# A change to a kernel

A Trainium2 kernel in raw Bass for eight cores. Each change is traced through the code before it is run; then its result is given, and at the end why.

## The inputs

From the reference program:

~~~python
kernel_name = 'mk_prb_d1_jaxref_4096_1995b4'
~~~

The reference program's inputs, by name, type and shape, before any split over the cores:

~~~text
L0_attn_x: float32 [1, 8192, 4096]
L0_attn_Wq: float32 [4096, 4096]
L0_attn_bq: float32 [4096]
L0_attn_Wk: float32 [4096, 4096]
L0_attn_bk: float32 [4096]
L0_attn_Wv: float32 [4096, 4096]
L0_attn_bv: float32 [4096]
L0_attn_bias_weight: float32 [16, 3]
L0_ffn_weight: float32 [4096, 4096]
~~~

## The kernel

This version passes the check below. Parts that the changes do not touch are left out, as marked.

~~~python
import contextlib
import math
import numpy as np
import ml_dtypes
import concourse.bass as bass
import concourse.mybir as mybir
F32 = mybir.dt.float32
BF16 = mybir.dt.bfloat16
A = mybir.AluOpType
AX = mybir.AxisListType.X
ACT = mybir.ActivationFunctionType
BF = ml_dtypes.bfloat16
L = 8192
DM = 4096
FS = 512
HD = 256
NM = 16
KCH = 32
NG = 8
NS = 16
MCN = 64
EPS = 1e-5
MAGIC = 12582912.0
KB = 1024
LA = 2
WSLOT = 12
TM = 3
# ... lines 28 to 57 left out
def build():
# ... lines 59 to 66 left out
    d_wf = nc.dram_tensor("wf", [DM, DM], F32, kind="ExternalInput").ap()
# ... lines 68 to 79 left out
    d_rows = nc.dram_tensor("rows_scr", [3, L], F32, kind="Internal").ap()
# ... lines 81 to 84 left out
    def at(name, shape, dtype, off):
        end = off + int(np.prod(shape[1:])) * mybir.dt.size(dtype)
        assert end <= ARENA_PP, (name, end)
        return nc.alloc_sbuf_tensor_at(name, shape, dtype, offset=base + off)
    RA, RB, RC, RD, RE, RF = (0, 32 * KB, 64 * KB + 256, 96 * KB + 256, 128 * KB + 256, 160 * KB + 256)
    RG = RF + 32 * KB
    wkT = at("wkT", [128, KCH, FS], BF16, RA)
    wqT = at("wqT", [128, KCH, FS], BF16, RB)
    wvT = at("wvT", [128, KCH, FS], BF16, RC)
    K_res = at("Kres", [128, 2, L], BF16, RA)
    V_res = at("Vres", [128, MCN, HD + 2], BF16, RB)
    wiT = at("wiT", [128, KCH, FS], BF16, RC)
    xn = [at(f"xn{i}", [128, KCH, 512], BF16, (RD, RE)[i]) for i in range(2)]
    xi = [at(f"xi{i}", [128, KCH, 512], BF16, (RD, RE)[i]) for i in range(2)]
    wqb = [at(f"wqb{i}", [128, 4, 512], BF16, RE + 4 * KB * i) for i in range(8)]
    wkl = [at(f"wkl{i}", [128, 2048], F32, (RE if i < 4 else RB - 32 * KB) + 8 * KB * i) for i in range(8)]
    ring = [at(f"ring{i}", [128, 2048], F32, RF + 8 * KB * i) for i in range(4)]
    ringb = [at(f"ringb{i}", [128, 2048], BF16, RF + 8 * KB * i) for i in range(4)]
    first = [at(f"first{i}", [128, 2048], F32, RC + 8 * KB * i) for i in range(4)]
    firstb = [at(f"firstb{i}", [128, 2048], BF16, RC + 8 * KB * i) for i in range(4)]
    stg = at("stg", [128, 2048], BF16, RG)
# ... lines 106 to 113 stand in the diff
    xs = [at(f"xs{i}", [128, HD], F32, RE + KB * i) for i in range(4)]
    yt = [at(f"yt{i}", [128, FS], F32, RF + 16 * KB + 2 * KB * i) for i in range(4)]
    _pk = [RG + 8 * KB + 256]
    def sb(n, s, d):
        off = _pk[0]
        t = at(n, s, d, off)
        _pk[0] = off + ((int(np.prod(s[1:])) * mybir.dt.size(d) + 31) // 32) * 32
        return t
    bv_bc = sb("bv_bc", [128, FS], F32)
    wfp = sb("wfp", [128, 64], F32)
    ones_f = sb("ones_f", [128, 128], F32)
    wft = sb("wft", [128, 1], F32)
    s_wcol = sb("s_wcol", [128, 1], F32)
    r_wcol = sb("r_wcol", [128, 1], F32)
    rec = sb("rec", [128, 4], F32)
# ... lines 129 to 134 stand in the diff
    sx_all = sb("sx_all", [128, 64], F32)
    rmul = sb("rmul", [128, 64], F32)
    ones_b = sb("ones_b", [128, 128], BF16)
    c_T = sb("c_T", [128, 256], BF16)
    bkT = sb("bkT", [128, 4], F32)
    bqT = sb("bqT", [128, 4], F32)
    bqTb = sb("bqTb", [128, 4], BF16)
    bqe = sb("bqe", [128, 4], F32)
    c_eps = sb("c_eps", [128, 1], F32)
    nmx = sb("nmx", [128, 4, NM], F32)
    nqk = sb("nqk", [128, 2], F32)
    nsr = sb("nsr", [128, 2], F32)
    eb = sb("eb", [128, 1], F32)
    st_bn = sb("st_bn", [128, 48], F32)
    st_mv = sb("st_mv", [128, 8, 2], F32)
# ... lines 150 to 155 stand in the diff
    c_bwT = at("c_bwT", [3, 2], F32, RA + 30 * KB + 768)
    c_A = at("c_A", [2, 64], F32, RA + 31 * KB)
    c_Abf = at("c_Abf", [2, 64], BF16, RA + 31 * KB + 256)
    es = contextlib.ExitStack()
# ... lines 160 to 166 stand in the diff
    s_bqm, s_bqe = sem("BQM"), sem("BQE")
    s_ld = [sem(f"LD{i}") for i in range(4)]
    s_vself, s_aself, s_pself = sem("VSELF"), sem("ASELF"), sem("PSELF")
# ... lines 170 to 178 left out
    s_mean, s_rs = sem("MEANS"), sem("RSTDS")
    s_rowm, s_rowr, s_rowf = sem("MEANROW"), sem("RSTDROW"), sem("RMULROW")
    s_bcm, s_bcr, s_bc2 = sem("MEANBC"), sem("RSTDBC"), sem("FFNBC")
    s_xc, s_sc, s_rm = sem("CENTRED"), sem("SCALED"), sem("RMUL")
    s_fold = sem("FOLD")
# ... lines 184 to 190 stand in the diff
    s_one = sem("VONES")
    s_q2 = [sem(f"Q2LD{i}") for i in range(2)]
    s_sr, s_ex, s_pv, s_ac, s_ae = sem("SCORE"), sem("EXP"), sem("PV"), sem("ACCDONE"), sem("ACCEV")
# ... lines 194 to 206 left out
    tiles = [("tm", 0, g) for g in range(4)]
    tiles += [("wq", 0, g) for g in range(4)]
    tiles += [("wv", 0, g) for g in range(8)]
    tiles += [("tm", m, g) for m in range(1, TM + 1) for g in range(8)]
    def units_of(m):
        if m < 4:
            return range(16 + 5 * (m - 2), 21 + 5 * (m - 2))
        return range(26 + 4 * (m - 4), min(30 + 4 * (m - 4), 4 * NM))
    plan = {}
    for m in range(2, NM):
# ... lines 217 to 226 stand in the diff
    def ring_free(t):
        if t[0] == "tm":
            u = 4 * t[1] + t[2] // 2
            if t[1] >= TM:
                return (s_rg, ranged(u)) if early_range(t[1], t[2] // 2) else (s_bs, 2 * u + t[2] % 2 + 1)
            return (s_xnt[1], u + 1) if t[2] % 2 else (s_tg, 8 * u + 8)
        if t[0] == "fm":
            return s_xc, 8 * (t[1] - TM) + t[2] + 1
# ... lines 235 to 237 left out
    def landed(t):
        if t[0] == "tm" and t[1] == 0 and t[2] >= 4:
# ... lines 240 to 244 left out
    def tm_tile(m, g):
        if m == 0 and g >= 4:
            return first[g - 4], firstb[g - 4]
        n = pos["tm", m, g]
        return ring[n % 4], ringb[n % 4]
# ... lines 250 to 271 stand in the diff
    def ring2_free(t):
        if t[0] == "xi":
            return s_xit, 8 * t[1] + t[2] + 1
        return s_t2, others.index(t) + 1
    flat3 = [("xi", lt, g) for lt in range(1, NS) for g in range(8)]
    pos3 = {t: n for n, t in enumerate(flat3)}
# ... lines 278 to 283 stand in the diff
        return (s_ac, 4 * (s + 1)) if mc == MCN - 1 else (s_pv, 63 * s + mc + 1)
    def tile_src(t):
        kind, m, g = t
        if kind == "fm":
# ... lines 288 to 290 left out
        if kind == "tm":
            r = (4 * m + g // 2) * 128
            return d_x[r:r + 128, (g % 2) * 2048:(g % 2 + 1) * 2048]
        if kind == "wf":
# ... lines 295 to 303 left out
    def sync_prog(e):
        for g in range(4):
            load(e, ("tm", 0, g))
        for g in range(4, 8):
            e.dma_start(out=first[g - 4][:], in_=tile_src(("tm", 0, g))).then_inc(s_tf[g - 4], 16)
# ... lines 309 to 314 left out
        for t in tiles[pos["tm", 1, 0]:]:
# ... lines 316 to 324 left out
        def q_load(s):
            h, lt = divmod(s, NS)
            e.dma_start(out=q2[s % 2][:], in_=d_qscr[h * HD:(h + 1) * HD, lt * 512:(lt + 1) * 512].rearrange(
                "(a p) t -> p a t", p=128)).then_inc(s_q2[s % 2], 16)
        e.wait_ge(s_xc, 8 * (NM - TM))
        e.wait_ge(s_bs, 8 * NM)
# ... lines 331 to 335 left out
        q_load(0)
# ... lines 337 to 340 left out
        for c in range(7):
            v_chunk(0, c)
        for sl in range(4):
# ... lines 344 to 358 stand in the diff
                            e.wait_ge(s_yst[lc], 16 * s)
                        else:
                            e.wait_ge(s_pg, 12 * NM)
                        e.dma_start(out=xs[lc][:], in_=d_xsl[r:r + 128, 0:HD]).then_inc(s_xs[lc], 16)
        for c in range(8):
            i = 15 * MCN + 8 * c + 7
            e.wait_ge(s_sr, i + 1)
# ... lines 366 to 382 left out
        for s in range(NS, 2 * NS):
            lt = s - NS
            e.wait_ge(s_sr, MCN * s)
            if s + 1 < 2 * NS:
                q_load(s + 1)
            for lc in range(4):
                if lt + 1 < NS:
# ... lines 390 to 392 left out
        for lc in range(4):
            e.wait_ge(s_out[lc], 16 * NS)
    def vector_prog(e):
        nv = [0]
        def then_self(inst):
            nv[0] += 1
# ... lines 399 to 404 stand in the diff
        def bilinear():
            e.wait_ge(s_cst, 16 * 7)
            e.wait_ge(s_amm, 1)
            then_self(e.tensor_mul(out=c_A[:], in0=pb[7][0:2, 0:64], in1=c_rc[:]))
            wait_self()
            then_self(e.tensor_add(out=c_A[:], in0=c_A[:], in1=c_dc[:]))
            then_self(e.tensor_copy(out=bqTb[:], in_=bqT[:]))
            wait_self()
            e.tensor_copy(out=c_Abf[:], in_=c_A[:]).then_inc(s_abf, 1)
        def range_half(src, g, last):
            then_self(e.reduce_max(out=mx2[:, g % 2, g // 2:g // 2 + 1], in_=src, axis=AX))
            e.tensor_reduce(out=mn2[:, g % 2, g // 2:g // 2 + 1], in_=src, axis=AX, op=A.min).then_inc(last, 1)
        def moments(m, lc):
            u = 4 * m + lc
            if u:
                e.wait_ge(s_mv, u)
            for h in range(2):
                e.wait_ge(*landed(("tm", m, 2 * lc + h)))
                src = tm_tile(m, 2 * lc + h)[0]
                for i in range(4):
                    j = h * 4 + i
                    inst = e.bn_stats(out=st_bn[:, j * 6:j * 6 + 6], in_=src[:, i * 512:(i + 1) * 512])
                    if i < 3:
                        then_self(inst)
                    else:
                        inst.then_inc(s_bs, 1)
            wait_self()
            e.wait_ge(s_bs, 2 * u + 2)
            if u >= 8:
                e.wait_ge(s_sd, u - 7)
            e.bn_aggr(out=st_mv[:, u % 8, :], in_=st_bn[:]).then_inc(s_mv, 1)
        def means(m, lc):
            u = 4 * m + lc
            e.wait_ge(s_mv, u + 1)
            e.tensor_copy(out=stat[:, m, 1, lc:lc + 1], in_=st_mv[:, u % 8, 0:1]).then_inc(s_mean, 1)
        def rstds(m, lc):
            u = 4 * m + lc
            e.wait_ge(s_sd, u + 1)
            e.reciprocal(out=stat[:, m, 0, lc:lc + 1], in_=st_sd[:, u % 8:u % 8 + 1]).then_inc(s_rs, 1)
        def spread(m, lc):
            if not early_range(m, lc):
                return
            for h in range(2):
                src = tm_tile(m, 2 * lc + h)[0][:]
                then_self(e.reduce_max(out=mx2[:, h, lc:lc + 1], in_=src, axis=AX))
                inst = e.tensor_reduce(out=mn2[:, h, lc:lc + 1], in_=src, axis=AX, op=A.min)
                if h == 0:
                    then_self(inst)
                else:
                    inst.then_inc(s_rg, 1)
            wait_self()
            e.wait_ge(s_rg, ranged(4 * m + lc))
            then_self(e.tensor_max(out=stat[:, m, 2, lc:lc + 1], in0=mx2[:, 0, lc:lc + 1], in1=mx2[:, 1, lc:lc + 1]))
            then_self(e.tensor_tensor(out=stat[:, m, 3, lc:lc + 1], in0=mn2[:, 0, lc:lc + 1],
                                      in1=mn2[:, 1, lc:lc + 1], op=A.min))
        def normed_tokens(m, lc):
            u = 4 * m + lc
            means(m, lc)
            rstds(m, lc)
            e.wait_ge(s_mean, u + 1)
            e.wait_ge(s_rs, u + 1)
            halves = tm_tile(m, 2 * lc), tm_tile(m, 2 * lc + 1)
            for h in range(2):
                if u:
                    e.wait_ge(s_tg, 8 * u - 4 + 4 * h)
                if h:
                    e.wait_ge(s_xnt[0], u + 1)
# ... lines 472 to 482 stand in the diff
        def centre(m, g):
            t = ring[pos["fm", m, g] % 4]
            p, part = g % 2, g // 2
            e.wait_ge(*landed(("fm", m, g)))
            if g == 0:
                e.wait_ge(s_bcm, 16 * (m - TM + 1))
                e.wait_ge(s_pg, 12 * (m - 1))
            e.tensor_tensor(out=xn[m % 2][:, 8 * part:8 * part + 8, 256 * p:256 * p + 256],
                            in0=chunks(t, 256), in1=bc[:, 1:2, 256 * p:256 * p + 256].broadcast_to([128, 8, 256]),
                            op=A.subtract).then_inc(s_xc, 1)
        def scale(m, r):
            n = 12 * m + r
            if r == 0:
# ... lines 496 to 501 stand in the diff
            spread(u // 4, u % 4)
        for lc in range(4):
            moments(0, lc)
            normed_tokens(0, lc)
# ... lines 506 to 511 left out
        def fold_evict(k):
            e.wait_ge(s_fold, k + 1)
# ... lines 514 to 573 stand in the diff
        e.reduce_max(out=nqk[:, 1:2], in_=nmx[:, 2:4, :].rearrange("p a b -> p (a b)"), axis=AX).then_inc(s_nq, 1)
        e.wait_ge(s_nsq, 1)
        then_self(e.tensor_mul(out=eb[:], in0=nsr[:, 0:1], in1=nsr[:, 1:2]))
# ... lines 577 to 579 left out
        def normalise(s):
            h, lt = divmod(s, NS)
            for lc in range(4):
                e.wait_ge(s_ae, 4 * s + lc + 1)
                then_self(e.reciprocal(out=rec[:, lc:lc + 1], in_=accs[:, lc, HD:HD + 1]))
            for lc in range(4):
# ... lines 586 to 589 left out
                e.scalar_tensor_tensor(out=dst, in0=accs[:, lc, 0:HD], scalar=rec[:, lc:lc + 1], in1=dst,
                                       op0=A.mult, op1=A.add).then_inc(s_nrm, 1)
        def stats2_end(s):
            wait_self()
# ... lines 594 to 600 stand in the diff
            then_self(e.tensor_sub(out=tmpa[:], in0=hi, in1=mean))
            then_self(e.tensor_sub(out=tmpb[:], in0=mean, in1=lo))
            wait_self()
            then_self(e.tensor_max(out=tmpa[:], in0=tmpa[:], in1=tmpb[:]))
            wait_self()
            then_self(e.tensor_mul(out=tmpa[:], in0=tmpa[:], in1=rstd))
            wait_self()
            then_self(e.tensor_scalar(out=sx_all[:, cols], in0=tmpa[:], scalar1=1.0 / 127.0, scalar2=1e-8,
                                      op0=A.mult, op1=A.max))
            wait_self()
# ... lines 611 to 616 stand in the diff
        def weight_scale():
            e.wait_ge(s_wfm, 1)
            then_self(e.tensor_scalar_mul(out=s_wcol[:], in0=pb[7][:, 0:1], scalar1=1.0 / (DM * DM)))
            wait_self()
            then_self(e.tensor_scalar_add(out=r_wcol[:], in0=s_wcol[:], scalar1=1e-8))
            wait_self()
            then_self(e.reciprocal(out=r_wcol[:], in_=r_wcol[:]))
            wait_self()
        def wi_group(t, g):
            then_self(e.tensor_scalar(out=t, in0=t, scalar1=r_wcol[:], scalar2=1.0,
                                      op0=A.mult, op1=A.min))
            wait_self()
            then_self(e.tensor_scalar(out=t, in0=t, scalar1=-1.0, scalar2=MAGIC, op0=A.max, op1=A.add))
            wait_self()
            e.tensor_scalar(out=wiT[:, 4 * g:4 * g + 4, :], in0=t, scalar1=MAGIC, scalar2=None,
                            op0=A.subtract).then_inc(s_t2, 1)
        def xi_tile(t, lt, g):
# ... lines 634 to 641 left out
            if lt == 1 and g == 0:
                for c in range(4):
                    e.wait_ge(s_yst[c], 16 * NS)
            if lt >= 2:
                e.wait_ge(s_ff, 4 * (lt - 2) + 2 * p + 2)
            e.tensor_scalar(out=xi[lt % 2][:, 8 * part:8 * part + 8, cols], in0=x_, scalar1=MAGIC, scalar2=MAGIC,
                            op0=A.add, op1=A.subtract).then_inc(s_xit, 1)
        for s in range(NS):
            if s == WSLOT:
                weight_scale()
            for k, t in enumerate(tiles2[s]):
                n = pos2[t]
                src = ring[n % 3][:]
                e.wait_ge(s_l2[n % 3], 16 * (n // 3 + 1))
                if t[0] == "tm":
                    range_half(src, t[2], s_t2)
                elif t[0] == "wf":
                    e.tensor_reduce(out=wfp[:, t[2]:t[2] + 1], in_=src, axis=AX, op=A.add,
                                    apply_absolute_value=True).then_inc(s_t2, 1)
                elif t[0] == "wi":
# ... lines 662 to 672 stand in the diff
        then_self(e.tensor_scalar_mul(out=sx_all[:], in0=sx_all[:], scalar1=s_wcol[:]))
        wait_self()
# ... lines 675 to 678 left out
        def ffn_out(lt, lc):
# ... lines 680 to 682 left out
            e.scalar_tensor_tensor(out=yt[lc][:], in0=pb[7][:], scalar=sx_all[:, n:n + 1], in1=yt[lc][:],
                                   op0=A.mult, op1=A.add).then_inc(s_y, 1)
        for lt in range(NS):
            normalise(NS + lt - 1)
            for lc in range(4):
                if lt + 1 < NS:
# ... lines 689 to 692 left out
    def scalar_prog(e):
        def std(m, lc):
            u = 4 * m + lc
            e.wait_ge(s_mv, u + 1)
            if u >= 8:
                e.wait_ge(s_rs, u - 7)
            e.activation(out=st_sd[:, u % 8:u % 8 + 1], in_=st_mv[:, u % 8, 1:2], func=ACT.Sqrt, bias=c_eps[:]).then_inc(s_sd, 1)
        def evict(m, r):
            n = 12 * m + r
            sl = n % 4
            if m >= TM and r < 8:
                e.wait_ge(s_sc, 8 * (m - TM) + r + 1)
            else:
                e.wait_ge(s_pg, n + 1)
            if m >= TM and r == 8:
                e.wait_ge(s_rs, 4 * m + 4)
            if n >= 4:
                e.wait_ge(s_ob[sl], 16 * (n // 4))
            src = pb[n % 6][:]
            if r < 8:
# ... lines 713 to 721 stand in the diff
                e.activation(out=ob[sl][:], in_=src, func=ACT.Copy,
                             scale=stat[:, m, 0, r - 8:r - 7]).then_inc(s_ev, 1)
            e.wait_ge(s_ev, n + 1)
            if r < 8:
                scr = d_kscr if r < 4 else d_qscr
                dst = scr[(r % 4) * 128:(r % 4 + 1) * 128, m * 512:(m + 1) * 512]
            else:
                dst = d_vscr[m * 512 + (r - 8) * 128:m * 512 + (r - 7) * 128, :]
            e.dma_start(out=dst, in_=ob[sl][:]).then_inc(s_ob[sl], 16)
        def wk_cast(g):
# ... lines 732 to 734 left out
            e.copy(out=wkT[:, 4 * g:4 * g + 4, :], in_=chunks(wkl[g], 512)).then_inc(s_wkc, 1)
        def tr_evict(m, lc):
            for q in range(8):
                t = 8 * (4 * m + lc) + q
                e.wait_ge(s_tg, t + 1)
                e.copy(out=xn[m % 2][:, 4 * q:4 * q + 4, lc * 128:(lc + 1) * 128],
                       in_=pb[tr_bank(m, t)][:].rearrange("p (a b) -> p a b", b=128)).then_inc(s_te, 1)
        for lc in range(4):
            std(0, lc)
            tr_evict(0, lc)
        for g in range(8):
            wk_cast(g)
        for r in range(4):
# ... lines 748 to 768 stand in the diff
        std(2, 1)
        for r in range(4):
            evict(1, r)
        for lc in range(4):
            tr_evict(2, lc)
            evict(1, 4 + 2 * lc)
# ... lines 775 to 790 stand in the diff
                e.wait_ge(s_ac, 4 * s + lc + 1)
                if s:
# ... lines 793 to 795 left out
                e.copy(out=accs[:, lc, :], in_=pb[lc][:, 0:HD + 1]).then_inc(s_ae, 1)
        for i in range(2 * NS * MCN):
            s, mc = divmod(i, MCN)
            e.wait_ge(s_sr, i + 1)
            if i >= 4:
                e.wait_ge(*pv_done(i - 4))
            e.activation(out=expS[i % 4][:], in_=pb[s_bank[i % 3]][:], func=ACT.Exp, bias=eb[:]).then_inc(s_ex, 1)
            if mc == 1 and s:
                acc_evict(s - 1)
        acc_evict(2 * NS - 1)
    def tensor_prog(e):
        e.wait_ge(s_cst, 16 * 7)
        e.matmul(pb[7][0:2, 0:64], c_bwT[:], c_bivf[:], start=True, stop=True).then_inc(s_amm, 1)
        def bias_mm():
            e.wait_ge(s_tdma, 16 * 32)
            e.wait_ge(s_abf, 1)
            for j in range(4):
                inst = e.matmul(pb[7][:, j:j + 1], c_T[:, (j // 2) * 128:(j // 2 + 1) * 128], bqTb[:, j:j + 1],
                                start=True, stop=True)
            inst.then_inc(s_bqm, 1)
        def bank_free(n):
            if n >= 6:
                e.wait_ge(s_ev, n - 5)
                k = n - 6
                m, r = divmod(k, 12)
                if r < 8:
                    e.wait_ge(s_sq, 8 * m + r + 1)
        def proj_group(m, r, w, k):
# ... lines 824 to 831 left out
            return e.matmul(pb[n % 6][:], lhs, rhs, start=(k == 0), stop=(k == KCH - 1))
        def streamed(m, r0, w, ready):
            for r in range(r0, r0 + 4):
                bank_free(12 * m + r)
            for g in range(8):
                ready(g)
                for k in range(4 * g, 4 * g + 4):
                    for r in range(r0, r0 + 4):
                        inst = proj_group(m, r, w, k)
                        if k == KCH - 1:
                            inst.then_inc(s_pg, 1)
        def transpose_group(m, t):
# ... lines 844 to 846 left out
                e.wait_ge(s_xnt[h], u + 1)
            prior = t - len(t_bank[m])
# ... lines 849 to 856 stand in the diff
                f = 4 * (q % 4) + j
                inst = e.matmul(pb[tr_bank(m, t)][:, j * 128:(j + 1) * 128], src[:, f * 128:(f + 1) * 128], c_id[:],
                                start=(j == 0), stop=(j == 3))
            inst.then_inc(s_tg, 1)
        def transpose_unit(m, lc):
            for q in range(8):
                transpose_group(m, 8 * (4 * m + lc) + q)
        def by_group(m, r, w):
            bank_free(12 * m + r)
            for k in range(KCH):
                if m == 1 and r % 2 == 0 and k % 4 == 0:
                    transpose_group(2, 8 * (8 + r // 2 - 2) + k // 4)
                if m >= TM and r == 0 and k % 8 == 0:
                    e.wait_ge(s_xc, 8 * (m - TM) + 2 * (k // 8) + 2)
                inst = proj_group(m, r, w, k)
# ... lines 872 to 885 stand in the diff
                k = 4 * g + kk
                if k >= 4:
                    e.wait_ge(s_fev[k % 2], (k - 4) // 2 + 1)
                if k == 1:
                    e.wait_ge(s_bqe, 1)
                if k == 2:
                    e.wait_ge(s_ev, 3)
                    e.wait_ge(s_sq, 3)
                if k == 3:
                    e.wait_ge(s_ev, 4)
                    e.wait_ge(s_sq, 4)
                for oc in range(4):
                    inst = e.matmul(pb[f_bank[k % 4]][:, oc * 128:(oc + 1) * 128],
# ... lines 899 to 901 left out
                inst.then_inc(s_fold, 1)
        def tokens_ready(m):
            e.wait_ge(s_te, 32 * (m + 1))
        def k_halves(m):
# ... lines 906 to 912 stand in the diff
                for r in range(4):
                    for k in range(KCH):
                        inst = e.matmul(pb[(12 * m + r) % 6][:, cols], wkT[:, k, r * 128:(r + 1) * 128],
                                        xn[m % 2][:, k, cols], start=(hf == 0 and k == 0),
                                        stop=(hf == 1 and k == KCH - 1))
                    if hf == 1:
                        inst.then_inc(s_pg, 1)
        def k_ready0(g):
            e.wait_ge(s_wkc, g + 1)
        def q_ready0(g):
            if g + 2 < 8:
                fold(g + 2)
            for i in range(2):
# ... lines 926 to 933 stand in the diff
                    transpose_unit(0, lc)
                tokens_ready(0)
# ... lines 936 to 939 left out
                streamed(0, 4, wqT, q_ready0)
                norm_mm(0, 0)
                norm_mm(0, 1)
                streamed(0, 8, wvT, v_ready0)
            else:
                if m == 1:
                    k_halves(1)
                elif m == 2:
# ... lines 948 to 956 stand in the diff
                e.wait_ge(s_q2[s % 2], 16 * (s // 2 + 1))
            if s in (0, NS) and mc % 8 == 0:
                e.wait_ge(s_kc[mc // 8], 16 * (s // NS + 1))
            if i == 0:
                e.wait_ge(s_nr, 4 * NM)
            if i == 1:
                e.wait_ge(s_ev, 12 * NM)
            if i >= 3:
                e.wait_ge(s_ex, i - 2)
            for d in range(2):
                inst = e.matmul(pb[s_bank[i % 3]][:], K_res[:, d, mc * 128:(mc + 1) * 128], q2[s % 2][:, d, :],
                                start=(d == 0), stop=(d == 1))
            inst.then_inc(s_sr, 1)
        def pv(i):
            s, mc = divmod(i, MCN)
# ... lines 972 to 974 left out
            if s in (0, NS) and mc % 8 == 0:
                e.wait_ge(s_vc[mc // 8], 16 * (s // NS + 1))
            for lc in range(4):
                if mc == 0 and s:
                    e.wait_ge(s_ae, 4 * (s - 1) + lc + 1)
                inst = e.matmul(pb[lc][:, 0:HD + 1], expS[i % 4][:, lc * 128:(lc + 1) * 128], V_res[:, mc, 0:HD + 1],
                                start=(mc == 0), stop=(mc == MCN - 1))
                if mc == MCN - 1:
                    inst.then_inc(s_ac, 1)
            if mc < MCN - 1:
                inst.then_inc(s_pv, 1)
        def ffn(lt, lc):
# ... lines 987 to 992 left out
            for k in range(KCH):
                inst = e.matmul(pb[7][:], xi[lt % 2][:, k, lc * 128:(lc + 1) * 128], wiT[:, k, :],
                                start=(k == 0), stop=(k == KCH - 1))
            inst.then_inc(s_ff, 1)
# ... lines 997 to 999 left out
        for i in range(NI):
            s, mc = divmod(i, MCN)
            if i == WSLOT * MCN:
                e.wait_ge(s_wfs, 1)
                e.matmul(pb[7][:, 0:1], ones_f[:], wft[:], start=True, stop=True).then_inc(s_wfm, 1)
            if s >= NS and mc % 16 == 0:
                ffn(s - NS, mc // 16)
# ... lines 1007 to 1009 left out
    def gpsimd_prog(e):
        for dst, src in ((c_bwT, d_bwT), (c_bivf, d_bivf), (c_rc, d_rc), (c_dc, d_dc), (bkT, d_bk), (bqT, d_bq),
                         (c_id, d_id)):
            e.dma_start(out=dst[:], in_=src).then_inc(s_cst, 16)
        e.wait_ge(*landed(("tm", 0, 5)))
# ... lines 1015 to 1018 left out
        for g in range(4, 8):
            e.wait_ge(*((s_xnt[1], g // 2 + 1) if g % 2 else (s_tg, 8 * (g // 2) + 8)))
# ... lines 1021 to 1050 stand in the diff
        e.dma_start(out=bv_bc[:], in_=d_bv[0:1, :].partition_broadcast(128)).then_inc(s_bvl, 16)
        e.wait_ge(s_bvl, 16)
        def y0_store(s):
            for lc in range(4):
# ... lines 1055 to 1063 stand in the diff
                        ).then_inc(s_bc2, 16)
        for s in range(NS):
            if s:
                y0_store(s - 1)
# ... lines 1068 to 1077 stand in the diff
            r = lt * 512 + lc * 128
            e.wait_ge(s_nrm, 64 + n + 1)
            e.dma_start(out=d_out[r:r + 128, :], in_=yt[lc][:]).then_inc(s_out[lc], 16)
        def y_bias(lt, lc):
            e.wait_ge(s_yl[lc], 32 * (lt + 1))
# ... lines 1083 to 1088 stand in the diff
            for lc in range(4):
                if lt:
                    out_store(lt - 1, lc)
            for lc in range(4):
                y_bias(lt, lc)
        for lc in range(4):
            out_store(NS - 1, lc)
# ... lines 1096 to 1102 left out
def make_in_maps(inputs, ncore=8):
# ... lines 1104 to 1112 left out
    wf = np.ascontiguousarray(np.asarray(inputs["L0_ffn_weight"], np.float32))
# ... lines 1114 to 1118 left out
    for c in range(ncore):
        sl = slice(FS * c, FS * (c + 1))
        m = dict(
# ... lines 1122 to 1128 left out
            wf=wf,
# ... lines 1130 to 1150 left out
~~~

## The check

Each version is built for the chip and then run in the instruction-level simulator with its race detector on. The run must end, and the outputs must be finite and agree with the reference within bounds. A version can fail by a data race, a semaphore race, a deadlock, NaN or inf, wrong values, a read of memory that it has not written, or a refusal by the build. The simulator fills memory that was never written with NaN and refuses most reads of bytes that still belong to an earlier tile.

## Change 1, to the kernel above

~~~diff
--- before.py
+++ after.py
@@ -106,8 +106,7 @@
     bc = at("bc", [128, 2, 512], F32, RG)
     c_id = at("c_id", [128, 128], BF16, RB + 32 * KB)
     ob = [at(f"ob{i}", [128, 512], BF16, RG + 4 * KB + KB * i) for i in range(4)]
-    sq = [at(f"sq{i}", [128, 512], BF16, RG + 8 * KB + KB * i) for i in range(2)]
-    sqs = [at(f"sqs{i}", [128, 512], BF16, RG + 10 * KB + KB * i) for i in range(2)]
+    sq = [at(f"sq{i}", [128, 512], BF16, RG + 8 * KB + KB * i) for i in range(4)]
     expS = [at(f"expS{i}", [128, 512], BF16, RF + 24 * KB + KB * i) for i in range(4)]
     q2 = [at(f"q2{i}", [128, 2, 512], BF16, RF + 28 * KB + 2 * KB * i) for i in range(2)]
     accs = at("accs", [128, 4, HD + 1], F32, RG + 4 * KB)
@@ -129,6 +128,7 @@
     tmpa = sb("tmpa", [128, 4], F32)
     tmpb = sb("tmpb", [128, 4], F32)
     tmpr = sb("tmpr", [128, 4], F32)
+    frow = [sb(f"frow{i}", [128, 32], F32) for i in range(4)]
     assert _pk[0] <= RG + 12 * KB
     _pk[0] = RG + 12 * KB
     stat = sb("stat", [128, NM, 4, 4], F32)
@@ -150,6 +150,7 @@
     st_sd = sb("st_sd", [128, 8], F32)
     mx2 = sb("mx2", [128, 2, 4], F32)
     mn2 = sb("mn2", [128, 2, 4], F32)
+    prow = sb("prow", [128, 32], F32)
     c_bivf = at("c_bivf", [3, 64], F32, RA + 30 * KB)
     c_rc = at("c_rc", [2, 64], F32, RA + 30 * KB + 256)
     c_dc = at("c_dc", [2, 64], F32, RA + 30 * KB + 512)
@@ -160,7 +161,7 @@
     pb = [es.enter_context(nc.psum_tensor(f"pb{i}", [128, 512], F32)) for i in range(8)]
     s_bank = (6, 4, 5)
     f_bank = (6, 7, 2, 3)
-    t_bank = ((4, 5, 6), (4, 5, 6, 7), (6,))
+    t_bank = ((4, 5, 6), (0, 1), (6,))
     def sem(name):
         return es.enter_context(nc.semaphore(name))
     s_cst, s_abf, s_amm, s_tdma, s_ini = sem("CST"), sem("ABF"), sem("AMM"), sem("TDMA"), sem("INI")
@@ -184,7 +185,8 @@
     s_fev = [sem(f"FOLDEV{i}") for i in range(2)]
     s_pg, s_ev = sem("PROJGROUP"), sem("PROJEV")
     s_ob = [sem(f"OBSTORE{i}") for i in range(4)]
-    s_sq, s_sqs, s_nm, s_nr = sem("SQUARE"), sem("SQSUM"), sem("NORMMM"), sem("NORMRED")
+    s_sq, s_nm, s_nr = sem("SQUARE"), sem("NORMMM"), sem("NORMRED")
+    s_pr, s_fr = sem("PROJROWS"), sem("FFNROWS")
     s_nq, s_nsq, s_eb = sem("NORMMAX"), sem("NORMSQRT"), sem("EXPBIAS")
     s_kc = [sem(f"KCHUNK{i}") for i in range(8)]
     s_vc = [sem(f"VCHUNK{i}") for i in range(8)]
@@ -217,10 +219,11 @@
         tm = [("tm", u // 4, 2 * (u % 4) + h) for u in units_of(m) for h in range(2)] if m < NM - 2 else []
         fm = [("fm", m + 1, g) for g in range(8)] if m + 1 < NM else []
         if m == 2:
-            order = tm[:8] + [t for p in zip(fm, tm[8:]) for t in p] + fm[len(tm) - 8:]
+            order = tm[:8] + fm + tm[8:]
+        elif m == 3:
+            order = tm[:2] + [t for p in zip(fm, tm[2:6]) for t in p] + fm[4:] + tm[6:]
         else:
-            n = min(len(tm), 8)
-            order = [t for p in zip(fm, tm) for t in p] + tm[n:] + fm[n:]
+            order = [t for p in zip(fm, tm[:4]) for t in p] + fm[len(tm[:4]):] + tm[4:]
         plan[m] = order
         tiles += order
     pos = {t: n for n, t in enumerate(tiles)}
@@ -250,22 +253,25 @@
     def wq_tile(g):
         return first[g - 4] if g >= 4 else ring[pos["wq", 0, g] % 4]
     def early_range(m, lc):
-        return m >= 7 and lc < 2
+        return m >= 6 and lc >= 2
     def ranged(u):
         return sum(early_range(v // 4, v % 4) for v in range(u + 1))
+    late = [u for u in range(4 * NM) if not early_range(u // 4, u % 4)]
     tiles2, nwf = [], 0
     for s in range(NS):
-        per = [("tm", s, g) for g in range(8) if not early_range(s, g // 2)]
-        for k in range(3 if s < 7 else 9):
-            if nwf < 64:
-                per.insert(2 * k + 1, ("wf", 0, nwf))
-                nwf += 1
+        n = 3 if s < WSLOT else 2
+        per = [("tm", u // 4, 2 * (u % 4) + h) for u in late[:n] for h in range(2)]
+        late = late[n:]
+        for k in range(min(6, 64 - nwf)):
+            per.insert(2 * k + 1, ("wf", 0, nwf))
+            nwf += 1
         if s == WSLOT:
             per += [("wi", 0, g) for g in range(8)]
         if s > WSLOT:
             per += [("xi", 0, g) for g in range(8) if g // 4 == s - WSLOT - 1]
         tiles2.append(per)
-    assert nwf == 64
+    assert nwf == 64 and not late
+    last_late = {m: max(g for per in tiles2 for k, m_, g in per if k == "tm" and m_ == m) for m in range(NM)}
     flat2 = [t for per in tiles2 for t in per]
     pos2 = {t: n for n, t in enumerate(flat2)}
     others = [t for t in flat2 if t[0] != "xi"]
@@ -278,6 +284,8 @@
     def norm_bank(m, j):
         return 7 if m == 1 else 6 + j % 2
     def tr_bank(m, t):
+        if m == 1 and t >= 48:
+            return 4 + t % 2
         return t_bank[m][t % len(t_bank[m])]
     def pv_done(i):
         s, mc = divmod(i, MCN)
@@ -344,15 +352,16 @@
             e.wait_ge(s_ob[sl], 16 * (3 * 16))
         v_chunk(0, 7)
         for s in range(NS):
-            if s >= 1:
-                e.wait_ge(s_sr, MCN * s)
-            q_load(s + 1)
             for k, t in enumerate(tiles2[s]):
+                if k == 2:
+                    if s >= 1:
+                        e.wait_ge(s_sr, MCN * s)
+                    q_load(s + 1)
                 n = pos2[t]
                 if n >= 3:
                     e.wait_ge(*ring2_free(flat2[n - 3]))
                 e.dma_start(out=ring[n % 3][:], in_=tile_src(t)).then_inc(s_l2[n % 3], 16)
-                if k == 1:
+                if k == 5 or k == len(tiles2[s]) - 1 < 5:
                     for lc in range(4):
                         r = s * 512 + lc * 128
                         if s >= 1:
@@ -399,6 +408,7 @@
             inst.then_inc(s_vself, 1)
         def wait_self():
             e.wait_ge(s_vself, nv[0])
+        e.memset(stat[:].rearrange("p a b c -> p (a b c)"), 0.0)
         e.memset(c_eps[:], EPS)
         e.memset(ones_b[:], 1.0)
         e.memset(c_T[:], 0.0).then_inc(s_ini, 1)
@@ -472,11 +482,6 @@
                 e.tensor_scalar(out=halves[0][1][:] if h else stg[:], in0=halves[h][0][:],
                                 scalar1=stat[:, m, 1, lc:lc + 1], scalar2=stat[:, m, 0, lc:lc + 1],
                                 op0=A.subtract, op1=A.mult).then_inc(s_xnt[h], 1)
-        def norm_sum(m, j):
-            e.wait_ge(s_sq, 8 * m + 2 * j + 2)
-            if 4 * m + j >= 2:
-                e.wait_ge(s_nm, 4 * m + j - 1)
-            e.tensor_tensor(out=sqs[j % 2][:], in0=sq[0][:], in1=sq[1][:], op=A.add).then_inc(s_sqs, 1)
         def norm_max(m, j):
             e.wait_ge(s_nm, 4 * m + j + 1)
             e.reduce_max(out=nmx[:, j, m:m + 1], in_=pb[norm_bank(m, j)][:], axis=AX).then_inc(s_nr, 1)
@@ -496,6 +501,13 @@
                 e.wait_ge(s_bcr, 16 * (m - TM + 1))
             e.wait_ge(s_pg, n + 1)
             e.tensor_tensor(out=pb[n % 6][:], in0=pb[n % 6][:], in1=bc[:, 0, :], op=A.mult).then_inc(s_sc, 1)
+        def proj_rows(m):
+            e.wait_ge(s_mean, min(4 * (m + 2) + 4, 4 * NM))
+            if m > 1:
+                e.wait_ge(s_rs, 4 * (m + 1) + 4)
+                e.wait_ge(s_rowr if m > 2 else s_rowm, 64 * (m - 2) if m > 2 else 64)
+            lo = min(m + 1, NM - 2)
+            e.transpose(out=prow[:], in_=stat[:, lo:lo + 2, :, :].rearrange("p a b c -> p (a b c)")).then_inc(s_pr, 1)
         def unit_stats(u):
             moments(u // 4, u % 4)
             means(u // 4, u % 4)
@@ -514,60 +526,49 @@
             e.tensor_copy(out=wqT[:, k, :], in_=pb[f_bank[k % 4]][:]).then_inc(s_fev[1], 1)
         for g in range(2):
             wq_cast(g)
-        norm_sum(0, 0)
-        norm_sum(0, 1)
         wq_cast(2)
         for g in range(8):
             if g + 3 < 8:
                 wq_cast(g + 3)
             for k in range(4 * g + 1, 4 * g + 4, 2):
                 fold_evict(k)
-        for j in range(2, 4):
-            norm_sum(0, j)
-            norm_max(0, j - 2)
-        for j in range(2, 4):
+        for j in range(2):
             norm_max(0, j)
         for lc in range(4):
             moments(1, lc)
             normed_tokens(1, lc)
-        moments(2, 0)
-        normed_tokens(2, 0)
-        moments(2, 1)
-        norm_sum(1, 0)
-        norm_sum(1, 1)
-        normed_tokens(2, 1)
-        moments(2, 2)
-        normed_tokens(2, 2)
-        norm_max(1, 0)
-        norm_sum(1, 2)
-        moments(2, 3)
-        normed_tokens(2, 3)
-        norm_max(1, 1)
-        norm_sum(1, 3)
+            if lc == 1:
+                norm_max(0, 2)
+                norm_max(0, 3)
+        for lc in range(4):
+            moments(2, lc)
+            if lc > 1:
+                norm_max(1, lc - 2)
+            normed_tokens(2, lc)
+        norm_max(1, 2)
         for lc in range(4):
             unit_stats(4 * TM + lc)
-        norm_max(1, 2)
+        proj_rows(1)
         norm_max(1, 3)
         for m in range(2, NM):
-            for u in range(4 * TM, 4 * TM + 4) if m == 2 else units_of(m - 1) if m < NM - 1 else ():
-                rstds(u // 4, u % 4)
             todo = plan[m]
-            for r in range(8):
-                for t in todo[r * len(todo) // 8:(r + 1) * len(todo) // 8]:
+            for r in range(12):
+                for t in todo[r * len(todo) // 12:(r + 1) * len(todo) // 12]:
                     if t[0] == "fm":
                         centre(t[1], t[2])
                     elif t[2] % 2:
                         unit_stats(4 * t[1] + t[2] // 2)
-                if m >= TM:
+                if m >= TM and r < 8:
                     scale(m, r)
-                if m >= TM and r in (1, 2):
-                    norm_max(m - 1, r + 1)
-                if r in (3, 5, 7):
-                    norm_sum(m, r // 2 - 1)
-            norm_max(m, 0)
-            norm_sum(m, 3)
-            norm_max(m, 1)
-        norm_max(NM - 1, 2)
+                if r == 1 and m > 2:
+                    norm_max(m - 1, 3)
+                if r == 6:
+                    for u in range(4 * TM, 4 * TM + 4) if m == 2 else units_of(m - 1) if m < NM - 1 else ():
+                        rstds(u // 4, u % 4)
+                    if m + 1 < NM:
+                        proj_rows(m)
+                if r in (6, 8, 10):
+                    norm_max(m, r // 2 - 3)
         norm_max(NM - 1, 3)
         e.wait_ge(s_nr, 4 * NM)
         then_self(e.reduce_max(out=nqk[:, 0:1], in_=nmx[:, 0:2, :].rearrange("p a b -> p (a b)"), axis=AX))
@@ -594,7 +595,7 @@
             mean, rstd = stat[:, s, 1, :], stat[:, s, 0, :]
             hi, lo = stat[:, s, 2, :], stat[:, s, 3, :]
             cols = slice(4 * s, 4 * s + 4)
-            late = slice(2, 4) if early_range(s, 0) else slice(0, 4)
+            late = slice(0, 2) if early_range(s, 3) else slice(0, 4)
             then_self(e.tensor_max(out=hi[:, late], in0=mx2[:, 0, late], in1=mx2[:, 1, late]))
             then_self(e.tensor_tensor(out=lo[:, late], in0=mn2[:, 0, late], in1=mn2[:, 1, late], op=A.min))
             wait_self()
@@ -611,6 +612,14 @@
             then_self(e.reciprocal(out=tmpr[:], in_=sx_all[:, cols]))
             wait_self()
             e.tensor_mul(out=rmul[:, cols], in0=tmpr[:], in1=rstd).then_inc(s_rm, 1)
+        def ffn_row_tiles(half):
+            e.wait_ge(s_rm, 8 * half + 8)
+            mean = nmx[:].rearrange("p a b -> p (a b)")[:, 32 * half:32 * half + 32]
+            then_self(e.tensor_copy(out=mean.rearrange("p (a b) -> p a b", b=4),
+                                    in_=stat[:, 8 * half:8 * half + 8, 1, :]))
+            wait_self()
+            e.transpose(out=frow[2 * half][:], in_=mean).then_inc(s_fr, 1)
+            e.transpose(out=frow[2 * half + 1][:], in_=rmul[:, 32 * half:32 * half + 32]).then_inc(s_fr, 1)
         def weight_mean():
             e.wait_ge(*ring2_free(("wf", 0, 63)))
             e.reduce_sum(out=wft[:], in_=wfp[:], axis=AX).then_inc(s_wfs, 1)
@@ -662,11 +671,13 @@
                     wi_group(chunks(ring[n % 3], 512), t[2])
                 else:
                     xi_tile(ring[n % 3], 0, t[2])
-                if k == 0 and s:
+                if k == 2 and s:
                     normalise(s - 1)
-                if t == ("tm", s, 7):
+                if t[0] == "tm" and t[2] == last_late[t[1]]:
                     e.wait_ge(*ring2_free(t))
-                    stats2_end(s)
+                    stats2_end(t[1])
+                    if t[1] in (7, 15):
+                        ffn_row_tiles(t[1] // 8)
                 if t == ("wf", 0, 63):
                     weight_mean()
         wait_self()
@@ -713,9 +724,9 @@
                 b = (bkT if r < 4 else bqe)[:, r % 4:r % 4 + 1]
                 e.activation(out=ob[sl][:], in_=src, func=ACT.Identity, bias=b).then_inc(s_ev, 1)
                 k = 8 * m + r
-                if k >= 2:
-                    e.wait_ge(s_sqs, k // 2)
-                e.activation(out=sq[r % 2][:], in_=src, func=ACT.Square, bias=b).then_inc(s_sq, 1)
+                if k >= 4:
+                    e.wait_ge(s_nm, k // 2 - 1)
+                e.activation(out=sq[r % 4][:], in_=src, func=ACT.Square, bias=b).then_inc(s_sq, 1)
             elif m < TM:
                 e.copy(out=ob[sl][:], in_=src).then_inc(s_ev, 1)
             else:
@@ -748,21 +759,26 @@
             evict(0, r)
         e.wait_ge(s_bqm, 1)
         e.copy(out=bqe[:], in_=pb[7][:, 0:4]).then_inc(s_bqe, 1)
-        for k in range(0, 32, 2):
-            e.wait_ge(s_fold, k + 1)
-            e.copy(out=wqT[:, k, :], in_=pb[f_bank[k % 4]][:]).then_inc(s_fev[0], 1)
-        e.wait_ge(s_bqe, 1)
-        for g in range(8):
+        def wv_cast(g):
             e.wait_ge(*landed(("wv", 0, g)))
             if g == 0:
                 e.wait_ge(s_wqc, 8)
             e.copy(out=wvT[:, 4 * g:4 * g + 4, :], in_=chunks(ring[pos["wv", 0, g] % 4], 512)).then_inc(s_wvc, 1)
-            if g == 3:
-                for r in range(4, 8):
-                    evict(0, r)
+        for k in range(0, 32, 2):
+            e.wait_ge(s_fold, k + 1)
+            e.copy(out=wqT[:, k, :], in_=pb[f_bank[k % 4]][:]).then_inc(s_fev[0], 1)
+            if k >= 18 and k % 4 == 2:
+                wv_cast((k - 18) // 4)
+        e.wait_ge(s_bqe, 1)
+        for r in range(4, 8):
+            evict(0, r)
+            wv_cast(r)
+        for lc in range(2):
+            std(1, lc)
+            tr_evict(1, lc)
         for r in range(8, 12):
             evict(0, r)
-        for lc in range(4):
+        for lc in range(2, 4):
             std(1, lc)
             tr_evict(1, lc)
         std(2, 0)
@@ -775,16 +791,16 @@
             if lc in (0, 1):
                 std(2, 2 + lc)
             evict(1, 5 + 2 * lc)
-        for u in range(4 * TM, 4 * TM + 4):
-            std(u // 4, u % 4)
         for m in range(2, NM):
+            prior = range(4 * TM, 4 * TM + 4) if m == 2 else list(units_of(m - 1))[2:] if m < NM - 1 else ()
+            now = list(units_of(m))[:2] if m < NM - 2 else ()
             for r in range(12):
                 if r == 11 and m == NM - 1:
                     e.wait_ge(s_nq, 1)
                     e.activation(out=nsr[:], in_=nqk[:], func=ACT.Sqrt).then_inc(s_nsq, 1)
                 evict(m, r)
-            for u in units_of(m) if m < NM - 2 else ():
-                std(u // 4, u % 4)
+                for u in prior if r == 3 else now[:1] if r == 5 else now[1:] if r == 8 else ():
+                    std(u // 4, u % 4)
         e.wait_ge(s_eb, 1)
         def acc_evict(s):
             for lc in range(4):
@@ -849,8 +865,11 @@
             if prior >= 0:
                 e.wait_ge(s_te, prior + 1)
             if t == 32:
-                e.wait_ge(s_ev, 12)
-            if t in (34, 35, 64):
+                e.wait_ge(s_ev, 8)
+                e.wait_ge(s_sq, 8)
+            if t in (48, 49):
+                e.wait_ge(s_ev, 11 + t - 48)
+            if t == 64:
                 e.wait_ge(s_nr, 4)
             src = tm_tile(m, 2 * (u % 4))[1] if h else stg
             for j in range(4):
@@ -872,14 +891,17 @@
             inst.then_inc(s_pg, 1)
         def norm_mm(m, j):
             q = 4 * m + j
-            e.wait_ge(s_sqs, q + 1)
+            e.wait_ge(s_sq, 2 * q + 2)
             if q >= 2:
                 e.wait_ge(s_nr, q - 1)
             if m == 1:
                 e.wait_ge(s_nr, q)
             if q == 8:
                 e.wait_ge(s_te, 96)
-            e.matmul(pb[norm_bank(m, j)][:], ones_b[:], sqs[j % 2][:], start=True, stop=True).then_inc(s_nm, 1)
+            for i in range(2):
+                inst = e.matmul(pb[norm_bank(m, j)][:], ones_b[:], sq[(2 * j + i) % 4][:], start=(i == 0),
+                                stop=(i == 1))
+            inst.then_inc(s_nm, 1)
         def fold(g):
             e.wait_ge(s_wqc, g + 1)
             for kk in range(4):
@@ -906,7 +928,7 @@
             for r in range(4):
                 bank_free(12 * m + r)
             for hf in range(2):
-                for lc in range(2 * hf, 2 * hf + 2):
+                for lc in range(2 * hf, 4 * hf):
                     transpose_unit(m, lc)
                 e.wait_ge(s_te, 32 * m + 16 * hf + 16)
                 cols = slice(hf * 256, (hf + 1) * 256)
@@ -926,8 +948,10 @@
                 e.wait_ge(s_fev[i], 2 * (g + 1))
         def v_ready0(g):
             e.wait_ge(s_wvc, g + 1)
-            if g >= 6:
-                norm_mm(0, g - 4)
+            if g in (4, 6):
+                norm_mm(0, g // 2)
+            if g in (5, 7):
+                transpose_unit(1, g // 2 - 2)
         for m in range(NM):
             if m == 0:
                 for lc in range(4):
@@ -948,9 +972,8 @@
                     tokens_ready(2)
                 for r in range(4 if m == 1 else 0, 12):
                     by_group(m, r, (wkT, wqT, wvT)[r // 4])
-                    if r in (6, 8, 10):
-                        norm_mm(m, r // 2 - 3)
-                norm_mm(m, 3)
+                    if r in (4, 6, 8, 10):
+                        norm_mm(m, r // 2 - 2)
         def qk(i):
             s, mc = divmod(i, MCN)
             if mc == 0:
@@ -1021,30 +1044,29 @@
             e.dma_start(out=first[g - 4][:], in_=tile_src(("wq", 0, g))).then_inc(s_wql[g], 16)
         for g in range(8):
             load(e, ("wv", 0, g))
-        rows = d_rows.rearrange("k (m c p) -> k m p c", c=4, p=128)
-        def row_store(k, m, ready, done):
-            e.wait_ge(ready, 4 * m + 4)
-            e.dma_start(out=rows[k, m], in_=stat[:, m, k, :], allow_slow_non_contiguous=True).then_inc(done, 16)
+        def row_store(k, m, col, done):
+            for b in range(4):
+                e.dma_start(out=d_rows[k, m * 512:(m + 1) * 512].rearrange("(c b i) -> b c i", b=4, i=32)[b],
+                            in_=prow[32 * b + col:32 * b + col + 4, :]).then_inc(done, 16)
         def row_load(k, m, done, landed_at, there):
             e.wait_ge(done, landed_at)
             e.dma_start(out=bc[:, k, :], in_=d_rows[k, m * 512:(m + 1) * 512].rearrange(
                 "(a b) -> a b", a=1).partition_broadcast(128)).then_inc(there, 16)
-        for m in range(TM + 1):
-            row_store(1, m, s_mean, s_rowm)
+        e.wait_ge(s_pr, 1)
+        row_store(1, TM, 20, s_rowm)
         e.wait_ge(s_tg, 32 * TM)
-        row_load(1, TM, s_rowm, 16 * (TM + 1), s_bcm)
-        for m in range(2, NM):
-            if m + 1 < NM:
-                row_store(0, m + 1, s_rs, s_rowr)
-            if m + 2 < NM:
-                row_store(1, m + 2, s_mean, s_rowm)
-            if m + 1 < NM:
-                if m >= TM:
-                    e.wait_ge(s_sc, 8 * (m - TM) + 8)
-                row_load(0, m + 1, s_rowr, 16 * (m + 2 - TM), s_bcr)
-            if m + 2 < NM:
+        row_load(1, TM, s_rowm, 64, s_bcm)
+        for m in range(2, NM - 1):
+            e.wait_ge(s_pr, m)
+            row_store(0, m + 1, 0 if m < NM - 2 else 16, s_rowr)
+            if m < NM - 2:
+                row_store(1, m + 2, 20, s_rowm)
+            if m >= TM:
+                e.wait_ge(s_sc, 8 * (m - TM) + 8)
+            row_load(0, m + 1, s_rowr, 64 * (m - 1), s_bcr)
+            if m < NM - 2:
                 e.wait_ge(s_xc, 8 * (m + 1 - TM) + 8)
-                row_load(1, m + 2, s_rowm, 16 * (m + 3), s_bcm)
+                row_load(1, m + 2, s_rowm, 64 * m, s_bcm)
         e.wait_ge(s_pg, 12 * 15 + 8)
         e.memset(V_res[:, :, HD:HD + 2], 1.0).then_inc(s_one, 1)
         e.wait_ge(s_nr, 4 * NM)
@@ -1055,9 +1077,15 @@
                 r = s * 512 + lc * 128
                 e.wait_ge(s_nrm, 4 * s + lc + 1)
                 e.dma_start(out=d_y0[r:r + 128, :], in_=xs[lc][:]).then_inc(s_yst[lc], 16)
+        def ffn_row_store(half):
+            e.wait_ge(s_fr, 2 * half + 2)
+            for k in range(2):
+                for b in range(4):
+                    e.dma_start(out=d_rows[1 + k, 4096 * half:4096 * half + 4096].rearrange(
+                        "(x b i) -> b x i", b=4, i=32)[b],
+                                in_=frow[2 * half + k][32 * b:32 * b + 32, :]).then_inc(s_rowf, 16)
         def ffn_rows(lt):
-            e.wait_ge(s_rowm, 16 * NM)
-            e.wait_ge(s_rowf, 16 * (NS if lt else 1))
+            e.wait_ge(s_rowf, 128 * (lt // 8 + 1))
             if lt:
                 e.wait_ge(s_xit, 8 * lt)
             e.dma_start(out=bc[:], in_=d_rows[1:3, lt * 512:(lt + 1) * 512].partition_broadcast(128)
@@ -1068,10 +1096,8 @@
             for lc in range(4):
                 e.wait_ge(s_xs[lc], 16 * (s + 1))
                 e.tensor_tensor(out=xs[lc][:], in0=xs[lc][:], in1=bv_bc[:, 0:HD], op=A.add).then_inc(s_xb, 1)
-            e.wait_ge(s_rm, s + 1)
-            e.dma_start(out=rows[2, s], in_=rmul[:, 4 * s:4 * s + 4],
-                        allow_slow_non_contiguous=True).then_inc(s_rowf, 16)
             if s == WSLOT:
+                ffn_row_store(0)
                 ffn_rows(0)
         def out_store(lt, lc):
             n = 4 * lt + lc
@@ -1083,6 +1109,7 @@
             e.tensor_tensor(out=yt[lc][:, HD:FS], in0=yt[lc][:, HD:FS], in1=bv_bc[:, HD:FS],
                             op=A.add).then_inc(s_yb, 1)
         y0_store(NS - 1)
+        ffn_row_store(1)
         for lt in range(NS):
             if lt + 1 < NS:
                 ffn_rows(lt + 1)
~~~

### Trace

1. Hunks in order.
   - `sq` grows from two tiles to four and `sqs` goes; the footprint RG+8..12 KB is unchanged.
   - `frow` (4 x 128 B) and `prow` (128 B) are new.
   - `t_bank[1]` becomes (0, 1), and `tr_bank` gives banks 4/5 for t >= 48.
   - `s_sqs` goes; `s_pr` and `s_fr` arrive.
   - `plan` orders, `early_range`, `late`/`tiles2` and `last_late` change.
   - Sync: `q_load` and the xs loads move to later k.
   - Vector: `stat` memset, `norm_sum` dropped, `proj_rows` and `ffn_row_tiles` added, main loop over 12 steps, `rstds` at r == 6.
   - Scalar: square guard on `s_nm`; `wv_cast`, `tr_evict(1, ..)` and `std` moved.
   - Tensor: t == 32/48/49 waits, two-matmul `norm_mm`, `k_halves`, `v_ready0`.
   - Gpsimd: row stores come from `prow`/`frow`.

2. Space. From RG+8 KB+256: bv_bc 2048, wfp 256, ones_f 512, seven 32-byte tiles 224, frow 512. With the 256 offset that is 3808 of 4096, so the assert holds. `prow` ends at about 204.25 KB + 3296 B = 212448 B. ARENA_PP stands in left-out lines, so that total is not judged.

3. Do four `sq` tiles get overwritten too early? k = 4 writes sq[0] after `s_nm` >= 1, k = 6 writes sq[2] after 2, and k = 8 writes sq[0] after 3. `norm_mm` j = 0 reads sq[0], sq[1] and j = 1 reads sq[2], sq[3]. `e.wait_ge(s_nm, k // 2 - 1)` names exactly the reader of the slot.

4. Transposes of m = 1. `range(2 * hf, 4 * hf)` is empty at hf = 0 and (2, 3) at hf = 1; units 0 and 1 come from `v_ready0` at g = 5 and 7. t = 32 enters bank 0, last used by n = 6 (bank 1 by n = 7); waits `s_ev` 8 and `s_sq` 8 cover both. V groups n = 8..11 sit in banks 2..5. t = 48 and 49 take banks 4 and 5 after `s_ev` 11 and 12. The n = 12, 13 groups reuse banks 0, 1 only after `s_te` >= 48. These banks are clean.

5. Does the scalar order block there? `evict(0, 7)` needs `s_nm` 2, and `norm_mm(0, 0)` and `(0, 1)` precede the V stream. `wv_cast(5)` follows `evict(0, 5)`, so g = 5 proceeds; `tr_evict(1, 0)` then drains the pair of banks. `normed_tokens(1, 1)` needs `s_tg` 40, reached at g = 5. That chain moves.

6. Row layout. The 32x32-block transpose makes prow[32b+j, i] = stat[32b+i, j]. Column 16*mm + 4*k + c gives 0 for rstd of m+1 and 20 for mean of m+2; at m = 14 `lo` is 14 and column 16 is rstd of 15. The DRAM view `(c b i)` puts it at token 128c+32b+i, which is right. Columns not yet computed read the memset zeros.

7. Is `prow` overwritten while a mean store still reads it? `proj_rows` for m > 2 waits only on `s_rowr`. The earlier `centre(m + 1, 0)` on the same engine waits `s_bcm`, whose load was issued after `e.wait_ge(done, landed_at)` on `s_rowm`. The mean store is therefore ordered transitively.

8. Can vector satisfy its own wait in `proj_rows(m)`? It waits `s_mean >= min(4 * (m + 2) + 4, 64)`, and only vector's `means` increments `s_mean`. The call comes at r == 6, after `todo[:7 * len // 12]`.
   - m = 2: needs 20. 18 entries, 7*18//12 = 10 done; `tm[:8]` is units 16..19, so the count is 20.
   - m = 3: needs 24. Ten entries done, idx 0..9; idx 9 is the odd half of u = 23, so the count is 24.
   - m = 4: needs 28. 16 entries, 112//12 = 9 done; u = 27 closes at idx 7, so the count is 28.
   - m = 5..12: units start at 4m+10, 16 entries, and the second unit closes at idx 7 of 9 done. The need is 4m+12, which is met.
   - m = 13: `units_of(13)` is range(62, min(66, 64)), units 62 and 63: four tm tiles, eight fm tiles, 12 entries. The order is fm0, tm0, fm1, tm1, fm2, tm2, fm3, tm3, fm4..fm7. Through r = 6 the slices cover 7*12//12 = 7 entries, idx 0..6, ending at fm3. tm3, whose odd g triggers `unit_stats(63)`, is idx 7 and belongs to r = 7.

9. Followed through at m = 13: `if m + 1 < NM: proj_rows(m)` runs with m + 1 = 14. The wait is min(4*15+4, 64) = 64. Means done are units 0..62, so `s_mean` is 63. The 64th increment is `means(15, 3)`, later in the same vector stream. Units 0..11 come from `normed_tokens` and the rest from `unit_stats`; no other printed place calls `means`. Vector cannot pass, on any schedule. Gpsimd then stays at `e.wait_ge(s_pr, 13)`, scalar runs dry behind vector's missing `scale` results, and tensor behind its missing `norm_max(13, 0)`.

10. Does anything stop earlier? `bn_aggr` at u = 4m+13 needs `s_sd` 4m+6, and from m = 5 on scalar has reached 4m+8 one m before (23 for a need of 22 at m = 4, 18 for 18 at m = 3). `std(20)` needs `s_rs` 13, given by the m = 2 `rstds`. `evict(m, 8)` needs `s_rs` 4m+4, and 4m+6 is there from m = 4 on (16 of 16 at m = 3). `norm_mm(m, 2)` needs `norm_max(m, 0)` at r == 6. None of these blocks first.

11. Phase two, briefly. `late` has 24 + 20 = 44 units; 12*3 + 4*2 = 44 uses them all, so the assert holds. Unit (7, 1) falls in s = 9, before gpsimd's `ffn_row_store(0)` at s = 12. Eight stores give 128 on `s_rowf`, matching `ffn_rows`.

12. Weighing: the buffers, banks and row layouts traced hold. The self-wait at m = 13 is certain and independent of timing, one entry short because that plan has 12 entries rather than 16. The forecast is a hang in projection, with vector waiting for `s_mean` 64 while it stands at 63.

Verdict before the run: it deadlocks (chance of passing: 3 in 100).

### Result

The version failed with a data race.

~~~text
RaceCondition: Single-core race (core 0)
READ(stat_125) without proper synchronization with prior op WRITE(stat_125) which is DVE instruction #350, but this READ is only synchronized with DVE instructions through #349.
Prior Instruction I-2386 : DVE Reciprocal out=[dt.float32@stat_125_set+80:[[256, 128], [1, 1]]] in=[dt.float32@st_sd_141_set+4:[[8, 128], [1, 1]]]  update:S[RSTDS]++1
Current Instruction I-2390 : DVE StreamTranspose out=[dt.float32@prow_144_set:[[32, 128], [1, 32]]] in=[dt.float32@stat_125_set+64:[[256, 128], [1, 32]]]  update:S[PROJROWS]++1
~~~

## Trying a fix

I-2390 is the transpose of `proj_rows(3)`: it reads `stat` from element 64, so blocks 4 and 5. I-2386, DVE #350, writes element 80, `stat[:, 5, 0, 0]`, the `rstds` of unit 20. `units_of(2)` ends with unit 20, so 21 reciprocals precede the transpose, while the new `e.wait_ge(s_rs, 4 * (m + 1) + 4)` counts 20 and reaches #349. The column goes unused, but the read still races. The wait must name the last reciprocal issued: 16 at m = 2, else `units_of(m - 1).stop`. The same slip lies in `spread`, whose last writes to `stat` need `wait_self()`. Steps 8 and 9 also hold: at m = 13 the wait for `s_mean` 64 precedes `unit_stats(63)` at r = 7, so that call moves there.

~~~diff
--- before.py
+++ after.py
@@ -505,6 +505,7 @@
             e.wait_ge(s_mean, min(4 * (m + 2) + 4, 4 * NM))
             if m > 1:
-                e.wait_ge(s_rs, 4 * (m + 1) + 4)
+                e.wait_ge(s_rs, 16 if m == 2 else units_of(m - 1).stop)
                 e.wait_ge(s_rowr if m > 2 else s_rowm, 64 * (m - 2) if m > 2 else 64)
+            wait_self()
             lo = min(m + 1, NM - 2)
             e.transpose(out=prow[:], in_=stat[:, lo:lo + 2, :, :].rearrange("p a b c -> p (a b c)")).then_inc(s_pr, 1)
@@ -566,6 +567,6 @@
                     for u in range(4 * TM, 4 * TM + 4) if m == 2 else units_of(m - 1) if m < NM - 1 else ():
                         rstds(u // 4, u % 4)
-                    if m + 1 < NM:
-                        proj_rows(m)
+                if r == (7 if m == NM - 3 else 6) and m + 1 < NM:
+                    proj_rows(m)
                 if r in (6, 8, 10):
                     norm_max(m, r // 2 - 3)
~~~

The waits become 16, 21, 26, 30 and so on up to 64, each equal to the reciprocals already issued, so none can block. `wait_self()` covers the spread of unit 63, which follows the last reciprocal at m = 13. At r = 7 there, `s_mean` is 64, and `scale(13, 7)` needs nothing from the new transpose. The remaining risk is a fault in the later attention phase or in the left-out lines that the early stop hid. Chance of passing: 72 in 100.

The patched version passed the check.

The run confirms that the race is gone and that the build, with its call at r = 7 for m = 13, ends with right values; it was not run on a chip. The patch cures the race. The `s_rs` line, `wait_self()` and the moved call were not tested apart, and the m = 13 hang was never run. Given up: `proj_rows(13)` now comes one step later. `wait_self()` adds needed order only there, since elsewhere the last reciprocal follows every `spread`. The try was therefore wrong to find the same slip in `spread`: in change 1 the reciprocals at r == 6 follow every `spread` issued so far, and the old `s_rs` threshold already counts at least one of them. The need at m = 13 comes from the patch's own move of the call to r = 7, behind the `spread` of unit 63.

## Why change 1 failed

The deciding rule is that a wait on a count covers the engine's instructions only up to the one that supplied it. The Trainium skill's VectorE page agrees that program order does not make a same-engine read-after-write safe.

Before the change `row_store` read only `stat[:, m, k, :]` after `4 * m + 4` counts, which is exactly the four units in its columns. Reciprocals of later units wrote other columns, so they needed no wait.

On a chip this pair does no harm: unit 20's rstd is column 16 of the block read and lands in `prow` rows 32b+16, while m = 3 stores only rows 32b+0 to 32b+3 and 32b+20 to 32b+23. The wait is real ordering, but no stored value depends on it. The separate m = 13 wait would still hang a chip (not run).

The trace in hindsight. Step 6 went wrong: "Columns not yet computed read the memset zeros." It assumed that every column outside the stored ones was idle, and never set `e.wait_ge(s_rs, 4 * (m + 1) + 4)` beside the `rstds` loop above the call. Step 7 checked only overwrites of `prow`, and step 8 only `s_mean`. Step 12's row layouts do hold as layouts, but no step had checked that the block read comes after every write into it.

Step 10 has a harmless slip: at m = 4, before its `rstds`, `s_rs` is 21, not 22; 20 is needed. At m = 15 it is 64, exactly the need.

The hang of steps 8 and 9 recounts correctly: 7 of 12 entries, `s_mean` 63 against 64. It is a second fault, later than m = 3, and no run reached it. The patched version lacks it: at r = 7 eight entries precede the call, including the one that closes unit 63.

To carry over. When a change replaces narrow column reads by one wide block read, list every pending write into the whole block, unused columns included, and compare each semaphore threshold with the last such write issued on the same engine.
